# A change to a kernel

A Trainium2 kernel in raw Bass. Each change is traced through the code before it is run; then its result is given, and at the end why.

## The inputs

The reference program's inputs, by name, type and shape:

~~~text
x: float32 [32, 128, 128]
ctx_1024: float32 [32, 77, 128]
mask_BxS2_bk0: bool [32, 77]
L0_attn_qkv_w: float32 [384, 128]
L0_attn_qkv_b: float32 [384]
L0_attn_proj_w: float32 [128, 128]
L0_attn_proj_b: float32 [128]
L0_xattn_rms_scale: float32 [128]
L0_xattn_q_w: float32 [4, 128, 32]
L0_xattn_kv_w: float32 [2, 1, 128, 32]
L0_xattn_out_w: float32 [4, 32, 128]
L0_ffn_clip_x: float32 [1]
L0_ffn_clip_down: float32 [1]
L0_ffn_w_gate: float32 [352, 128]
L0_ffn_w_up: float32 [352, 128]
L0_ffn_w_down: float32 [128, 352]
L1_attn_Wq: float32 [128, 128]
L1_attn_bq: float32 [128]
L1_attn_Wk: float32 [128, 128]
L1_attn_bk: float32 [128]
L1_attn_Wv: float32 [128, 128]
L1_attn_bv: float32 [128]
L1_xattn_ln1_w: float32 [128]
L1_xattn_ln1_b: float32 [128]
L1_xattn_ln2_w: float32 [128]
L1_xattn_ln2_b: float32 [128]
L1_xattn_Wq: float32 [128, 1024]
L1_xattn_Wkv: float32 [128, 2048]
L1_xattn_Wo: float32 [1024, 128]
L1_ffn_attn_mask: bool [512, 512]
L1_ffn_Wg: float32 [128, 16]
L1_ffn_Wq: float32 [16, 128, 64]
L1_ffn_bq: float32 [16, 64]
L1_ffn_Wkv: float32 [16, 128, 128]
L1_ffn_bkv: float32 [16, 128]
L1_ffn_Wo: float32 [16, 64, 128]
L1_ffn_bo: float32 [128]
L1_ffn_ln_g: float32 [128]
L1_ffn_ln_b: float32 [128]
L2_attn_Wq: float32 [128, 128]
L2_attn_Wk: float32 [128, 128]
L2_attn_Wv: float32 [128, 128]
L2_attn_Wo: float32 [128, 128]
L2_attn_bo: float32 [128]
L2_xattn_Wq: float32 [128, 512]
L2_xattn_Wkv: float32 [128, 1024]
L2_xattn_null_kv: float32 [2, 64]
L2_xattn_ln_q_g: float32 [512]
L2_xattn_ln_q_b: float32 [512]
L2_xattn_ln_out_g: float32 [512]
L2_xattn_ln_out_b: float32 [512]
L2_xattn_Wout: float32 [512, 128]
L2_ffn_shared_gate: float32 [256, 128]
L2_ffn_shared_up: float32 [256, 128]
L2_ffn_shared_down: float32 [128, 256]
L2_ffn_gate_w: float32 [8, 128, 256]
L2_ffn_up_w: float32 [8, 128, 256]
L2_ffn_down_w: float32 [8, 256, 128]
L2_ffn_router_w: float32 [8, 128]
L2_ffn_routing_bias: float32 [8]
L3_attn_W_DQ: float32 [128, 32]
L3_attn_b_DQ: float32 [32]
L3_attn_W_UQ: float32 [32, 1024]
L3_attn_b_UQ: float32 [1024]
L3_attn_W_DKV: float32 [128, 32]
L3_attn_b_DKV: float32 [32]
L3_attn_W_UK: float32 [32, 1024]
L3_attn_b_UK: float32 [1024]
L3_attn_W_UV: float32 [32, 1024]
L3_attn_b_UV: float32 [1024]
L3_attn_W_QR: float32 [32, 256]
L3_attn_b_QR: float32 [256]
L3_attn_W_KR: float32 [128, 32]
L3_attn_b_KR: float32 [32]
L3_attn_W_O: float32 [1024, 128]
L3_attn_b_O: float32 [128]
L3_xattn_Wv: float32 [8, 8]
L3_xattn_Wk: float32 [8, 8]
L3_xattn_Wq: float32 [8, 8]
L3_xattn_Wo: float32 [128, 128]
L3_xattn_bo: float32 [128]
L3_ffn_router_w: float32 [8, 128]
L3_ffn_w_gate: float32 [8, 128, 256]
L3_ffn_w_up: float32 [8, 128, 256]
L3_ffn_w_down: float32 [8, 256, 128]
~~~

## The kernel

This version passes the check below. Parts that the changes do not touch are left out, as marked.

~~~python
import numpy as np
from contextlib import ExitStack
import concourse.bass as bass
import concourse.mybir as mybir
F32 = mybir.dt.float32
BF16 = mybir.dt.bfloat16
U8 = mybir.dt.uint8
U32 = mybir.dt.uint32
I32 = mybir.dt.int32
ALU = mybir.AluOpType
ACT = mybir.ActivationFunctionType
AX = mybir.AxisListType
REDUCE_MAX = bass.bass_isa.ReduceOp.max
B, S, D = 32, 128, 128
SC = 77
# ... lines 16 to 19 left out
        self.sem, self.n = scope.semaphore(name), per_step
        scope.signals.append(self)
    def wait(self, eng, t, k):
        eng.wait_ge(self.sem, t * self.n + (k + 1))
# ... lines 24 to 29 left out
        self.passed = self.semaphore("waits_passed")
        return self
    def sb(self, name, shape, dt=F32):
        return self.stack.enter_context(self.nc.sbuf_tensor(f"{self.name}_{name}", shape, dt))
    def ps(self, name, shape, dt=F32):
        return self.stack.enter_context(self.nc.psum_tensor(f"{self.name}_{name}", shape, dt))
    def semaphore(self, name):
        sem = self.nc.alloc_semaphore(f"{self.name}_{name}")
        self.sems.append(sem)
        return sem
    def counter(self, name, per_step=1):
        return Signal(self, name, per_step)
    def begin(self):
        for s in self.signals:
            self.nc.gpsimd.sem_inc(s.sem, 1)
        self.signals.clear()
        self.nc.all_engine_barrier()
# ... lines 47 to 51 left out
def settle(eng, passed):
    eng.sem_inc(passed, 1)
# ... lines 54 to 72 left out
        def _(dve):
            dve.wait_ge(made, 4)
            nc.vector.reduce_sum(c["mask8"][:, :], c["head_mask"][:, :, :], axis=AX.X)
    nc.clear_and_free_semaphores([made])
    nc.all_engine_barrier()
def normalize(nc, c, name, src, P, dstT, stages, scale=None, shift=None, token_out=None,
              loads=None):
# ... lines 80 to 82 left out
    two = len(stages) == 2
# ... lines 84 to 88 left out
        part = sc.sb("factor_parts", [P, 3, G])
# ... lines 90 to 92 left out
        ps = [sc.ps(f"tp{i}", [128, 512]) for i in range(2)]
# ... lines 94 to 129 left out
            def _(sp):
                if loads:
                    loads["dma"](sp)
# ... lines 133 to 237 left out
def attention(nc, c, name, cfg, load, before):
    with Scope(nc, name) as sc:
        b = load(sc)
        start_loads(sc, b, before)
        H, U, TK = cfg["heads"], cfg["units"], cfg["keys"]
        NB, R = 2, min(4, U)
# ... lines 244 to 247 left out
        GP = cfg["proj_groups"]
# ... lines 249 to 253 left out
        post, masked = cfg.get("post"), cfg.get("masked")
        nmax = sc.sb("neg_max", [128, H])
        sums = sc.sb("sums", [128, 2, H])
        rsum = sc.sb("rsum", [128, 2, HU])
        P_sb = sc.sb("probs", [128, R, HU, TK])
        PT_sb = sc.sb("probs_t", [128, 2, HU, KC, 128])
        OT_sb = sc.sb("heads_out_t", [128, 2, WO // 128, 128])
        Sm = sc.sb("masked_scores", [128, NB, HU, TK]) if masked else None
        S_ps = [sc.ps(f"scores{i}", [128, 512]) for i in range(NB)]
        PT_ps = sc.ps("pt", [128, 512])
        O_ps = [sc.ps(f"o{i}", [128, 512]) for i in range(2)]
        pr_ps = [sc.ps(f"proj{i}", [128, 512]) for i in range(2)]
        out_ps = sc.ps("out", [128, 512])
        tile_ready = sc.counter("tile_ready")
        projected = sc.counter("projected", GP)
        proj_copied = sc.counter("proj_copied", GP)
        posted = sc.counter("posted")
        post_part = sc.counter("post_part", 2)
        scored = sc.counter("scored", U)
        mask_part = sc.counter("mask_part", U)
        maxed = sc.counter("maxed", U)
        exped = sc.counter("exped", U)
        turned = sc.counter("turned", U)
        turned_copied = sc.counter("turned_copied", U)
        weighted = sc.counter("weighted", U)
        inverted = sc.counter("inverted", U)
        divided = sc.counter("divided", U)
        piece_copied = sc.counter("piece_copied", NP)
        out_filled = sc.counter("out_filled")
        biased = sc.counter("biased")
        added = sc.counter("added")
        loaded, nloads = b["loaded"], b["loads"]
# ... lines 286 to 309 left out
            def _(pool):
                if "bo" in b:
                    pool.wait_ge(loaded, 16 * nloads)
                def tile_copy(t, s):
                    if not isinstance(t, int) or t >= 2:
                        projected.wait_steps(pool, t - 1)
                    settle(pool, sc.passed)
                    for dst, src in b["tiles"](t, s):
                        last = nc.gpsimd.tensor_copy(dst, src)
                    last.then_inc(tile_ready.sem, 1)
                def slot(t, s, u, first, last):
                    if u == 0 and not last:
                        tile_copy(t + 1, 1 - s)
                    if u == 1 and "bo" in b:
                        settle(pool, sc.passed)
                        nc.gpsimd.tensor_tensor(c["x"][:, t, :], c["x"][:, t, :], b["bo"], ALU.add) \
                            .then_inc(biased.sem, 1)
                steps(pool, lambda: tile_copy(0, 0), slot, lambda: None)
# ... lines 328 to 342 left out
                    cfg["proj"](b, g, s, pr_ps[g % 2]).then_inc(projected.sem, 1)
# ... lines 344 to 350 left out
                    cfg["scores"](b, u, s, S_ps[u % NB]).then_inc(scored.sem, 1)
# ... lines 352 to 379 left out
                        last = nc.tensor.matmul(out_ps[:, 0:128], OT_sb[:, s, m, :], b["wo"](m),
                                                start=(m == 0), stop=(m == n - 1))
# ... lines 382 to 423 left out
                    cfg["copy"](b, g, s, pr_ps[g % 2]).then_inc(proj_copied.sem, 1)
# ... lines 425 to 499 left out
                def add(t):
                    out_filled.wait(dve, t, 1)
                    if "bo" in b:
                        biased.wait(dve, t, 1)
                    settle(dve, sc.passed)
                    xs = c["x"][:, t, :]
                    nc.vector.tensor_tensor(xs, out_ps[:, 0:128], xs, ALU.add).then_inc(added.sem, 1)
# ... lines 507 to 529 left out
def loader(nc, sc, items, name="loaded"):
    loaded = sc.semaphore(name)
# ... lines 532 to 534 left out
    return dict(loaded=loaded, loads=len(items), dma=dma)
def start_loads(sc, b, before):
    sc.begin()
    before(b)
# ... lines 539 to 542 left out
def narrow_heads(nc, c, name, TK, scale, load, before):
    J = 4
    with Scope(nc, name) as sc:
        b = load(sc)
        loaded, nloads = b["loaded"], b["loads"]
        cur = sc.sb("keys_pair", [128, 2, 2 * TK])
# ... lines 549 to 556 left out
        P = sc.sb("probs_t", [TK, 2, 4, J, 128])
        rden = sc.sb("inverse_sums", [128, 2, 128])
        OT = sc.sb("heads_out_t", [128, 2, 128])
        zeroed = sc.semaphore("zeroed")
# ... lines 561 to 575 left out
        S_ps = sc.ps("scores", [128, 2, 512])
        ST_ps = sc.ps("scores_t", [128, 4, 512])
        pr_ps = sc.ps("proj", [128, 512])
        o_ps = sc.ps("o", [128, 512])
        o_at, den_at = o_ps[:, 0:128], o_ps[:, 128:256]
        top_at, out_at = S_ps[:, 0, 0:128], S_ps[:, 1, 0:128]
# ... lines 582 to 586 left out
        v_copied = sc.counter("v_copied")
        scored = sc.counter("scored", 2)
        maxed = sc.counter("maxed", 2)
# ... lines 590 to 592 left out
        exped = sc.counter("exped")
        weighted = sc.counter("weighted")
        inverted = sc.counter("inverted")
        divided = sc.counter("divided")
        out_filled = sc.counter("out_filled")
        biased = sc.counter("biased")
        added = sc.counter("added")
        def has(t, n):
            return not isinstance(t, int) or 0 <= t + n < B
        def steps(eng, before, slot, after):
# ... lines 603 to 612 left out
        with nc.Block() as block:
# ... lines 614 to 619 left out
                    nc.gpsimd.tensor_copy(cur[:, s, :], b["keys"](g)).then_inc(pair_ready.sem, 1)
                def slot(t, i, g):
                    if i % 2 == 0 and has(t, 2):
                        pair_copy(g + 1, 1 - i // 2)
                    settle(pool, sc.passed)
                    nc.gpsimd.tensor_tensor(c["x"][:, t, :], c["x"][:, t, :], b["bo"], ALU.add).then_inc(biased.sem, 1)
                steps(pool, lambda: pair_copy(0, 0), slot, lambda: None)
            @block.tensor
            def _(pe):
# ... lines 629 to 636 left out
                    nc.tensor.matmul(pr_ps[:, 0:256], b["wq"], b["queries"](g), start=True, stop=True)
                    nc.tensor.matmul(pr_ps[:, 256:256 + 2 * TK], b["wk"], cur[:, s, :], start=True, stop=True) \
# ... lines 639 to 646 left out
                def scores(t, i, g, half):
# ... lines 648 to 659 left out
                def turn(t, s):
                    maxed.wait(pe, t, 2)
                    settle(pe, sc.passed)
                    nc.tensor.transpose(top_at, top[:, s, :, :].rearrange("p u r -> p (u r)"), c["ident"][:, :]) \
                        .then_inc(top_turned.sem, 1)
# ... lines 665 to 678 left out
                def weigh(t, i, g, half):
# ... lines 680 to 691 left out
                def output(t, s):
                    divided.wait(pe, t, 1)
                    settle(pe, sc.passed)
                    nc.tensor.matmul(out_at, OT[:, s, :], b["wo"], start=True, stop=True).then_inc(out_filled.sem, 1)
# ... lines 696 to 719 left out
                def after():
# ... lines 721 to 723 left out
                    added.wait_steps(pe, B - 1)
# ... lines 725 to 727 left out
            def _(act):
                act.wait_ge(loaded, 16 * nloads)
# ... lines 730 to 739 left out
                def exps(t, s):
                    t_scored.wait(act, t, 1)
                    if not isinstance(t, int) or t >= 2:
                        weighted.wait(act, t - 2, 1)
                    settle(act, sc.passed)
                    nc.scalar.activation(P[:, s, :, :, :].rearrange("p u j k -> p u (j k)"), ST_ps[0:TK, :, :], ACT.Exp,
                                         scale=scale).then_inc(exped.sem, 1)
                def slot(t, i, g):
                    exps(t, i % 2)
                    if i % 2 == 0 and has(t, 2):
                        q_copy(g + 1, 1 - i // 2, t)
                steps(act, lambda: q_copy(0, 0, 0), slot, lambda: None)
            @block.vector
            def _(dve):
                if "prepare_dve" in b:
                    b["prepare_dve"](dve)
                dve.wait_ge(loaded, 16 * nloads)
# ... lines 757 to 775 left out
                def v_copy(g, s, t):
                    v_projected.wait(dve, g, 1)
                    if not isinstance(t, int) or t >= 2:
                        weighted.wait(dve, t - 2, 1)
# ... lines 780 to 787 left out
                    i.then_inc(v_copied.sem, 1)
                def maxima(t, s, half):
                    scored.wait(dve, t, half + 1)
# ... lines 791 to 793 left out
                    nc.vector.tensor_reduce(top[:, s, 2 * half:2 * half + 2, 0:J],
                                            S_ps[:, :, 0:J * TK].rearrange("p a (j k) -> p a j k", j=J), AX.X, ALU.max) \
                        .then_inc(maxed.sem, 1)
                def top_copy(t, s):
                    top_turned.wait(dve, t, 1)
                    if not isinstance(t, int) or t >= 2:
# ... lines 800 to 802 left out
                def divide(t, s):
                    weighted.wait(dve, t, 1)
                    settle(dve, sc.passed)
                    nc.vector.reciprocal(rden[:, s, :], den_at).then_inc(inverted.sem, 1)
                    inverted.wait(dve, t, 1)
                    if not isinstance(t, int) or t >= 2:
                        out_filled.wait(dve, t - 2, 1)
                    settle(dve, sc.passed)
                    nc.vector.tensor_tensor(OT[:, s, :], o_at, rden[:, s, :], ALU.mult).then_inc(divided.sem, 1)
                def add(t):
                    out_filled.wait(dve, t, 1)
                    biased.wait(dve, t, 1)
                    settle(dve, sc.passed)
                    xs = c["x"][:, t, :]
                    nc.vector.tensor_tensor(xs, out_at, xs, ALU.add).then_inc(added.sem, 1)
                def slot(t, i, g):
                    if has(t, 1):
                        for half in range(2):
                            maxima(t + 1, 1 - i % 2, half)
                        top_copy(t + 1, 1 - i % 2)
                    if has(t, -2):
                        add(t - 2)
                    if has(t, -1):
                        divide(t - 1, 1 - i % 2)
                    if has(t, 2 - i % 2):
                        if i % 2 == 0:
                            k_copy(g + 1, 1 - i // 2, t)
                        else:
                            v_copy(g + 1, 1 - i // 2, t)
                def before():
                    k_copy(0, 0, 0)
                    v_copy(0, 0, 0)
                    for half in range(2):
                        maxima(0, 0, half)
                    top_copy(0, 0)
                def after():
                    divide(B - 1, 1)
                    for t in (B - 2, B - 1):
                        add(t)
                steps(dve, before, slot, after)
def l0_attention(nc, c, T, before):
    def load(sc):
        w = sc.sb("wqkv", [128, 384])
        wo = sc.sb("wo", [128, 128])
        bqk = sc.sb("bqk", [128, 2])
        bv = sc.sb("bv", [128, 2, 128])
        bo = sc.sb("bo", [128, 128])
        qb = T["L0_attn_qkv_b"]
        b = loader(nc, sc, [(w[:, :], T["L0_attn_qkv_w"]), (wo[:, :], T["L0_attn_proj_w"]),
                            (bqk[:, :], qb[0:256].rearrange("(a p) -> p a", p=128)),
                            (bv[:, 0, :], row(qb[256:384]).to_broadcast([128, 128])),
                            (bv[:, 1, :], row(qb[256:384]).to_broadcast([128, 128])),
                            (bo[:, :], row(T["L0_attn_proj_b"]).to_broadcast([128, 128]))])
        b.update(wq=w[:, 0:128], wk=w[:, 128:256], wv=w[:, 256:384], wo=wo[:, :], bo=bo[:, :],
                 bq=bqk[:, 0:1], bk=bqk[:, 1:2], bv=bv[:, :, :].rearrange("p a e -> p (a e)"),
                 queries=lambda g: c["nT"][:, bass.ds(g * 256, 256)], keys=lambda g: c["nT"][:, bass.ds(g * 256, 256)])
        return b
# ... lines 860 to 884 stand in the diff
                 (bits[:, :], T["mask_BxS2_bk0"].rearrange("(a b) k -> a (b k)", a=1).to_broadcast([128, B * SC])),
                 (wq[:, 0, :, :], qw.rearrange("n d h -> d n h"))]
        for half in range(2):
            o, i = slice(16 * half, 16 * half + 16), slice(16 - 16 * half, 32 - 16 * half)
            items.append((wq[:, 1, :, o], qw[:, :, i].rearrange("n d h -> d n h")))
            for n in range(4):
                items.append((wk[:, 1, n, o], kw[0, 0, :, i]))
# ... lines 892 to 952 stand in the diff
    KH = 103
    with Scope(nc, "l1_xattn") as sc:
        wq = sc.sb("wq", [128, 1024])
        wkv = sc.sb("wkv", [128, 2048])
        wo = sc.sb("wo", [128, 8, 128])
        cur = sc.sb("tile", [128, 2, 2 * KH])
        q = sc.sb("q_t", [128, 2, 8, 128])
        k = sc.sb("k_t", [128, 2, 8, NK])
        v = sc.sb("v", [KH, 2, 2, 1024])
        nmax = sc.sb("neg_max", [128, 2, 2, 2])
        sums = sc.sb("sums", [128, 2, 4])
        rsum = sc.sb("rsum", [128, 4, 4])
        P = sc.sb("probs", [128, 4, 4, 2 * KH])
        PT = sc.sb("probs_t", [KH, 2, 2, 512])
        OT = sc.sb("heads_out_t", [128, 2, 8, 128])
        zeroed = sc.semaphore("zeroed")
        b = loader(nc, sc, [(wq[:, :], T["L1_xattn_Wq"]), (wkv[:, :], T["L1_xattn_Wkv"]),
                            (wo[:, :, :], T["L1_xattn_Wo"].rearrange("(m p) d -> p m d", p=128))])
        loaded, nloads = b["loaded"], b["loads"]
        def prepare_pool(pool):
            nc.gpsimd.memset(cur[:, :, NK:2 * KH], 0.0)
            nc.gpsimd.memset(P[:, :, :, NK:2 * KH], 0.0).then_inc(zeroed, 1)
        b["prepare_pool"] = prepare_pool
        start_loads(sc, b, before)
        S_ps = sc.ps("scores", [128, 2, 2, 512])
        PT_ps = sc.ps("pt", [128, 512])
        O_ps = sc.ps("o", [128, 512])
        pr_ps = sc.ps("proj", [128, 2, 512])
        tile_ready = sc.counter("tile_ready")
# ... lines 982 to 984 left out
        v_copied = sc.counter("v_copied", 4)
        scored = sc.counter("scored", 4)
        maxed = sc.counter("maxed", 4)
        exped = sc.counter("exped", 4)
        inverted = sc.counter("inverted", 4)
        divided = sc.counter("divided", 4)
        turned = sc.counter("turned", 8)
        turned_copied = sc.counter("turned_copied", 8)
        weighted = sc.counter("weighted", 4)
        o_copied = sc.counter("o_copied", 4)
        out_filled = sc.counter("out_filled")
        added = sc.counter("added")
        def earlier(t, s, u, lag):
            n = u - lag
            back = -(n // 4)
            if isinstance(t, int) and t - back < 0:
                return None
            return t - back, (s + back) % 2, n % 4
        def live(n):
            return n is not None and (not isinstance(n[0], int) or n[0] < B)
        def steps(eng, before, slot, after):
# ... lines 1006 to 1008 left out
            with eng.Fori(0, (B - 2) // 2) as it:
# ... lines 1010 to 1016 left out
        def has(t, n):
            return not isinstance(t, int) or 0 <= t + n < B
        sc.begin()
        with nc.Block() as block:
            @block.gpsimd
            def _(pool):
                def tile_copy(t, s):
                    if not isinstance(t, int) or t >= 2:
                        v_projected.wait(pool, t - 2, 4)
                    settle(pool, sc.passed)
                    nc.gpsimd.tensor_copy(cur[:, s, 0:SC], c["cT"][:, bass.ds(t * SC, SC)])
                    nc.gpsimd.tensor_copy(cur[:, s, SC:NK], c["nT"][:, bass.ds(t * 128, 128)]).then_inc(tile_ready.sem, 1)
                def divide(t, u):
                    inverted.wait(pool, t, u + 1)
                    settle(pool, sc.passed)
                    nc.gpsimd.tensor_tensor(P[:, u, :, 0:NK], P[:, u, :, 0:NK],
                                            rsum[:, u, :].unsqueeze(2).to_broadcast([128, 4, NK]), ALU.mult) \
                        .then_inc(divided.sem, 1)
                def slot(t, s, u):
                    if u == 0 and has(t, 1):
                        tile_copy(t + 1, 1 - s)
                    n = earlier(t, s, u, 1)
                    if live(n):
                        divide(n[0], n[2])
                steps(pool, lambda: tile_copy(0, 0), slot, lambda: None)
            @block.tensor
            def _(pe):
                pe.wait_ge(loaded, 16 * nloads)
                pe.wait_ge(zeroed, 1)
                def project(t, s, i):
                    bank = pr_ps[:, (i + 1 - s) % 2, :]
                    if i == 0:
                        tile_ready.wait(pe, t, 1)
                        if has(t, -1):
                            v_copied.wait(pe, t - 1, 4)
                    elif i == 1:
                        if not isinstance(t, int) or t >= 3:
                            added.wait(pe, t - 3, 1)
                        elif t >= 1:
                            v_copied.wait(pe, t - 1, 3)
                    elif i < 8:
                        qk_copied.wait(pe, t, i - 1)
                    else:
                        v_copied.wait(pe, t, i - 7)
# ... lines 1061 to 1071 left out
                    else:
                        half, kc = (i - 6) // 2, (i - 6) % 2
# ... lines 1074 to 1076 left out
                def output(t, s):
                    o_copied.wait(pe, t, 4)
                    if has(t, 2):
                        v_copied.wait(pe, t + 2, 3)
                    else:
                        v_copied.wait(pe, B - 1, 4)
                        added.wait_steps(pe, t)
# ... lines 1084 to 1087 left out
                    last.then_inc(out_filled.sem, 1)
                def scores(t, s, u):
                    qk_copied.wait(pe, t, 3 + u)
                    n = earlier(t, s, u, 2)
                    if n:
                        exped.wait(pe, n[0], n[2] + 1)
# ... lines 1094 to 1099 left out
                    last.then_inc(scored.sem, 1)
                def turn(t, u, pair):
                    if pair == 0:
                        divided.wait(pe, t, u + 1)
# ... lines 1104 to 1113 left out
                def weigh(t, s, u):
# ... lines 1115 to 1155 left out
            def _(act):
                act.wait_ge(loaded, 16 * nloads)
                def qk_copy(t, s, i):
# ... lines 1159 to 1162 left out
                    bank = pr_ps[:, (i + 1 - s) % 2, :]
                    if i < 2:
                        last = nc.scalar.activation(q[:, s, 4 * i:4 * i + 4, :].rearrange("p m k -> p (m k)"), bank, ACT.Copy,
                                                    scale=float(HD) ** -0.5)
# ... lines 1167 to 1171 left out
                def exps(t, u, jj):
# ... lines 1173 to 1177 left out
                    for eo in range(2):
                        hh = 2 * jj + eo
                        last = nc.scalar.activation(P[:, u, hh, 0:NK], S_ps[:, u % 2, eo, jj * NK:(jj + 1) * NK], ACT.Exp,
                                                    bias=nmax[:, u % 2, eo, jj:jj + 1],
                                                    accum_out=sums[:, u % 2, hh:hh + 1])
# ... lines 1183 to 1200 left out
            def _(dve):
                def v_copy(t, s, i):
                    half, kc = (i - 6) // 2, (i - 6) % 2
# ... lines 1204 to 1209 left out
                def maxima(t, u):
                    scored.wait(dve, t, u + 1)
                    settle(dve, sc.passed)
                    nc.vector.tensor_reduce(nmax[:, u % 2, :, :], S_ps[:, u % 2, :, 0:2 * NK]
                                            .rearrange("p e (j k) -> p e j k", j=2), AX.X, ALU.max, negate=True) \
                        .then_inc(maxed.sem, 1)
                def invert(t, u):
                    exped.wait(dve, t, u + 1)
                    settle(dve, sc.passed)
                    nc.vector.reciprocal(rsum[:, u, :], sums[:, u % 2, :]).then_inc(inverted.sem, 1)
                def copy_turned(t, u, pair):
# ... lines 1221 to 1226 left out
                def o_copy(t, s, u):
# ... lines 1228 to 1234 left out
                def add(t, s):
                    out_filled.wait(dve, t, 1)
                    settle(dve, sc.passed)
                    xs = c["x"][:, t, :]
                    nc.vector.tensor_tensor(xs, pr_ps[:, 1 - s, 0:128], xs, ALU.add).then_inc(added.sem, 1)
# ... lines 1240 to 1263 left out
def l3_attention(nc, c, T, before):
    H, DK, DC = 8, 128, 32
    DB = DC + 1
    KR = 64
    scale = float(DK + DC) ** -0.5
    with Scope(nc, "l3_prep") as pre:
# ... lines 1270 to 1276 left out
        filled, loaded = pre.semaphore("filled"), pre.semaphore("loaded")
        with Scope(nc, "l3_fold") as sc:
            ups = sc.sb("w_up", [DB, 3, H * DK])
            turned_w = sc.sb("w_up_t", [128, 3, H, DB])
            wo = sc.sb("wo", [128, H, 128])
            bo = sc.sb("bo", [1, 128])
            bias_row = sc.sb("bias_row", [1, 128])
            turned, copied, folded = (sc.semaphore(n) for n in ("turned", "copied", "folded"))
# ... lines 1285 to 1350 left out
            kk = sc.sb("keys", [KR + 32, 2, 128])
# ... lines 1352 to 1354 left out
                        tiles=lambda t, s: [(cur[:, s, :], c["nT"][:, bass.ds(t * 128, 128)])],
# ... lines 1356 to 1358 left out
                nc.tensor.matmul(bank[0:DB, 0:128], wdq[:, :], b["cur"][:, s, :], start=True, stop=True)
                return nc.tensor.matmul(bank[0:KR + 32, 128:256], wdk[:, :], b["cur"][:, s, :], start=True, stop=True)
# ... lines 1361 to 1374 left out
        def scores(b, u, s, bank):
            for j in range(2):
                last = nc.tensor.matmul(bank[:, j * 128:(j + 1) * 128], b["qq"][:, s, 2 * u + j, :], b["kk"][:, s, :],
                                        start=True, stop=True)
            return last
        def weigh(b, h, s, bank, pts):
            r = 32 * (h % 4)
            return nc.tensor.matmul(bank[r:r + 32, (h // 4) * 128:(h // 4 + 1) * 128], b["vb"][:, s, :], pts[0],
                                    start=True, stop=True)
# ... lines 1384 to 1388 left out
def l3_cross_attention(nc, c, T, before):
    H, HD = 16, 8
    def load(sc):
        w = sc.sb("w_heads", [128, 3, 128])
        wo = sc.sb("wo", [128, 128])
# ... lines 1394 to 1396 left out
        mask_made, spread = sc.semaphore("mask_made"), sc.semaphore("weights_spread")
# ... lines 1398 to 1417 left out
        b.update(wq=w[:, 0, :], wk=w[:, 1, :], wv=w[:, 2, :], wo=wo[:, :], bo=bo[:, :], prepare_pool=prepare_pool,
                 prepare_dve=prepare_dve, prepared=(spread, 1),
                 queries=lambda g: c["nT"][:, bass.ds(g * 256, 256)], keys=lambda g: c["cT"][:, bass.ds(g * 2 * SC, 2 * SC)])
# ... lines 1421 to 1443 left out
def route_and_mix(nc, c, T, name, E, sigmoid_first, router, bias, experts, before):
    shared = len(experts) > 1
    NE = E + (1 if shared else 0)
    G, N = 4, B // 4
    with Scope(nc, name) as sc:
# ... lines 1449 to 1452 left out
        cur = sc.sb("tiles", [128, 2, 512])
# ... lines 1454 to 1466 left out
        start_loads(sc, dict(dma=dma), before)
        with Scope(nc, name + "_route") as rt:
# ... lines 1469 to 1479 left out
            index_made, values_ready, top_part, gates_ready, sig_done = (
                rt.semaphore(n) for n in ("index_made", "values_ready", "top_part", "gates_ready", "sig_done"))
# ... lines 1482 to 1484 left out
                def _(pool):
                    nc.gpsimd.iota(iota_i[:, :, :], pattern=[[0, B], [1, E]], base=0, channel_multiplier=0) \
                        .then_inc(index_made, 1)
# ... lines 1488 to 1525 left out
                        nc.vector.tensor_copy(cur[:, 0, :], c["nT"][:, bass.ds(it * 1024, 512)]) \
# ... lines 1527 to 1552 left out
        tile_ready = sc.counter("tile_ready")
# ... lines 1554 to 1557 left out
        weighted = sc.counter("weighted", NE)
        added = sc.counter("added", NE)
# ... lines 1560 to 1564 left out
        def steps(eng, body, last):
            body(0, 0, True)
            with eng.Fori(0, (N - 2) // 2) as it:
                for s in range(2):
                    body(it * 2 + 1 + s, (1 + s) % 2, False)
            body(N - 1, (N - 1) % 2, False)
            last(N - 1, (N - 1) % 2)
# ... lines 1572 to 1579 left out
                    nc.gpsimd.tensor_copy(cur[:, s, :], c["nT"][:, bass.ds(t * 512, 512)]).then_inc(tile_ready.sem, 1)
# ... lines 1581 to 1626 left out
            def _(act):
                def body(t, s, first):
                    for n in range(2 * NE):
                        hidden_done.wait(act, t, n + 1)
                        two_back(h_done, act, t, n)
                        nc.scalar.activation(SG[:, n % 2, :], gu[n % 2][0][:, :], ACT.Silu).then_inc(silu_done.sem, 1)
                steps(act, body, lambda t, s: None)
# ... lines 1634 to 1666 left out
    scale = float(D) ** -0.5
# ... lines 1668 to 1674 left out
        cur = sc.sb("tiles", [128, 2, 512])
# ... lines 1676 to 1678 left out
        Sm = sc.sb("masked", [128, 2, G, 128])
        P = sc.sb("probs", [128, 2, G, 128])
        nmax = sc.sb("neg_max", [128, 2, G])
        sums = sc.sb("sums", [128, 2, G])
# ... lines 1683 to 2262 left out
            def _(pool):
                pool.wait_ge(scaled, 1)
                nc.gpsimd.partition_all_reduce(amax[:, 0:1], mx[:, 0:1], 128, REDUCE_MAX) \
                    .then_inc(all_max, 1)
            @block.scalar
            def _(act):
                act.wait_ge(b["loaded"], 16 * b["loads"])
                nc.scalar.activation(clip[:, :], clip[:, :], ACT.Sigmoid).then_inc(clipped, 1)
# ... lines 2271 to 2386 left out
            def _(pool):
                pool.wait_ge(scaled, 3)
                nc.gpsimd.partition_all_reduce(amax[:, 1:2], mx[:, 0:1], 128, REDUCE_MAX) \
                    .then_inc(all_max, 1)
# ... lines 2391 to 2521 left out
                def _(sp):
                    sp.dma_start(rows.rearrange("(p s) d -> p s d", s=B), tok[:, :, :]).then_inc(stored, 16)
                    sp.wait_ge(stored, 16)
                @block.gpsimd
                def _(pool):
                    nc.gpsimd.iota(iota_i[:, :, :], pattern=[[0, E], [1, B]], base=0, channel_multiplier=0)
                    nc.gpsimd.iota(base_i[:, :], pattern=[[0, 1]], base=0, channel_multiplier=B).then_inc(index_made, 1)
# ... lines 2529 to 2592 left out
                def _(pool):
                    for e in range(E):
                        for k in range(CAP):
                            nc.gpsimd.indirect_dma_start(
                                out=hg[:, e, k, :], out_offset=None, in_=rows,
                                in_offset=bass.IndirectOffsetOnAxis(ap=idx[:, e, k:k + 1], axis=0)).then_inc(gathered[e // GE], 16)
# ... lines 2599 to 2671 left out
                def _(pe):
                    pe.wait_ge(summed, 4)
                    nc.tensor.transpose(s_ps[:, :], att[:, :, :].rearrange("p n e -> p (n e)"), c["ident"][:, :]) \
                        .then_inc(turned, 1)
                    pe.wait_ge(part, 4)
                    nc.tensor.transpose(p_ps[:, :], pt[:, :], c["ident"][0:64, 0:64]).then_inc(back, 1)
                @block.scalar
                def _(act):
                    act.wait_ge(part, 2)
                    nc.scalar.activation(pt[:, :], s_ps[:, :], ACT.Exp, bias=nm[:, 0:1], scale=scale,
                                         accum_out=ssum[:, 0:1]).then_inc(exped, 1)
# ... lines 2683 to 2723 left out
                def _(sp):
                    sp.wait_ge(scattered, 16 * E * CAP)
                    sp.dma_start(tok[:, :, :], rows.rearrange("(p s) d -> p s d", s=B)).then_inc(fetched, 16)
                    sp.wait_ge(fetched, 16)
# ... lines 2728 to 2799 left out
                def _(dve):
                    gain_and_add(dve, nc.vector, part[0], slice(0, 22))
                @block.gpsimd
                def _(pool):
                    gain_and_add(pool, nc.gpsimd, part[1], slice(22, B))
def program(nc, T, out, stop):
    with ExitStack() as keep:
        def sb(name, shape, dt=F32):
            return keep.enter_context(nc.sbuf_tensor(name, shape, dt))
# ... lines 2809 to 2816 left out
            def _(sp):
                sp.dma_start(c["x"][:, :, :], T["x"].rearrange("b s d -> s b d")).then_inc(inputs_in, 16)
                sp.dma_start(c["ctx"][:, :, :], T["ctx_1024"].rearrange("b s d -> s b d")).then_inc(inputs_in, 16)
                sp.wait_ge(inputs_in, 32)
# ... lines 2821 to 2836 left out
                    def _(sp):
                        b["dma"](sp)
                        sp.wait_ge(b["loaded"], 16 * b["loads"])
# ... lines 2840 to 2865 left out
            def _(sp):
                sp.dma_start(out.rearrange("b s d -> s b d"), c["x"][:, :, :]).then_inc(stored, 16)
                sp.wait_ge(stored, 16)
# ... lines 2869 to 2901 left out
~~~

## The check

Each version is built for the chip and then run in the instruction-level simulator with its race detector on. The run must end, and the outputs must be finite and agree with the reference within bounds. A version can fail by a data race, a semaphore race, a deadlock, NaN or inf, wrong values, a read of memory that it has not written, or a refusal by the build. The simulator fills memory that was never written with NaN and refuses most reads of bytes that still belong to an earlier tile.

## Change 1, to the kernel above

~~~diff
--- before.py
+++ after.py
@@ -860,25 +860,31 @@
     narrow_heads(nc, c, "l0_attn", 128, 8.0 ** -0.5, load, before)
 def l0_cross_attention(nc, c, T, before):
     H, HD = 4, 32
-    MASK_FILL, UNBOUNDED = -2.3819763e+38, 3.4028234e+38
+    MASK_FILL, ABOVE = -2.3819763e+38, 3.4028234e+38
     NQK = 128 + SC
-    def load(sc):
+    R = 4
+    with Scope(nc, "l0_xattn") as sc:
         wq = sc.sb("wq", [128, 2, 4, 32])
         wk = sc.sb("wk", [128, 2, 4, 32])
         wv = sc.sb("wv", [128, 32])
         wo = sc.sb("wo", [128, 128])
         rms = sc.sb("rms", [128, 2])
         table = sc.sb("rope", [128, 2, NQK])
-        cur = sc.sb("tile", [128, 2, NQK])
-        raw = sc.sb("raw", [128, 2, NQK])
-        turned = sc.sb("rotated", [128, 2, NQK])
+        cur = sc.sb("context_tile", [128, R, SC])
+        turned = sc.sb("rotated", [128, 2, 2, NQK])
         qk = sc.sb("qk_t", [128, 2, NQK])
-        v = sc.sb("v", [SC, 2, 32])
+        v = sc.sb("v", [SC, R, 32])
         bits = sc.sb("mask_bytes", [128, B * SC], U8)
-        keep = sc.sb("keep", [128, B * SC])
-        fill = sc.sb("fill", [128, B * SC])
+        bound = sc.sb("bound", [128, B * SC])
+        Sm = sc.sb("masked_scores", [128, 2, 2, 2, SC])
+        nmax = sc.sb("neg_max", [128, 2, 4])
+        sums = sc.sb("sums", [128, 2, 4])
+        rsum = sc.sb("rsum", [128, 2, 4])
+        P = sc.sb("probs", [128, 2, 4, SC])
+        PT = sc.sb("probs_t", [SC, 2, 512])
+        OT = sc.sb("heads_out_t", [128, 2, 128])
         scaled = sc.semaphore("weights_scaled")
-        masks = sc.semaphore("masks_ready")
+        table_scaled = sc.semaphore("table_scaled")
         qw, kw = T["L0_xattn_q_w"], T["L0_xattn_kv_w"]
         items = [(wv[:, :], kw[1, 0]), (wo[:, :], T["L0_xattn_out_w"].rearrange("n h d -> (n h) d")),
                  (rms[:, 0:1], column(T["L0_xattn_rms_scale"])), (table[:, :, :], T["rope"]),
@@ -892,61 +898,224 @@
         for n in range(4):
             items.append((wk[:, 0, n, :], kw[0, 0]))
         b = loader(nc, sc, items)
-        def prepare_act(act):
-            nc.scalar.activation(rms[:, 1:2], rms[:, 0:1], ACT.Copy, bias=1.0).then_inc(scaled, 1)
-            act.wait_ge(scaled, 1)
-            for w in (wq[:, :, :, :], wk[:, :, :, :], wv[:, :]):
-                last = nc.scalar.activation(w, w, ACT.Copy, scale=rms[:, 1:2])
-            last.then_inc(scaled, 1)
-        def prepare_dve(dve):
-            dve.wait_ge(b["loaded"], 16 * b["loads"])
-            nc.vector.tensor_copy(keep[:, :], bits[:, :]).then_inc(masks, 1)
-            dve.wait_ge(masks, 1)
-            nc.vector.tensor_scalar(fill[:, :], keep[:, :], -MASK_FILL, MASK_FILL, ALU.mult, ALU.add)
-            nc.vector.tensor_scalar(keep[:, :], keep[:, :], UNBOUNDED, None, ALU.mult).then_inc(masks, 1)
-            dve.wait_ge(masks, 2)
-            nc.vector.tensor_tensor(fill[:, :], fill[:, :], keep[:, :], ALU.add).then_inc(masks, 1)
-            dve.wait_ge(masks, 3)
-        b.update(wq=wq, wk=wk, wv=wv, cur=cur, raw=raw, turned=turned, qk=qk, vb=v, table=table,
-                 prepare_act=prepare_act, prepare_dve=prepare_dve, prepared=(scaled, 2),
-                 tiles=lambda t, s: [(cur[:, s, 0:128], c["nT"][:, bass.ds(t * 128, 128)]),
-                                     (cur[:, s, 128:NQK], c["cT"][:, bass.ds(t * SC, SC)])],
-                 mask=lambda t: (MASK_FILL, fill[:, bass.ds(t * SC, SC)]),
-                 wo=lambda m: wo[:, :])
-        return b
-    def proj(b, g, s, bank):
-        if g == 0:
-            for i in range(2):
-                o = i * NQK
-                nc.tensor.matmul(bank[:, o:o + 128], b["wq"][:, i, :, :].rearrange("p n h -> p (n h)"),
-                                 b["cur"][:, s, 0:128], start=True, stop=True)
-                last = nc.tensor.matmul(bank[:, o + 128:o + NQK], b["wk"][:, i, :, :].rearrange("p n h -> p (n h)"),
-                                        b["cur"][:, s, 128:NQK], start=True, stop=True)
-            return last
-        return nc.tensor.matmul(bank[0:SC, 0:32], b["cur"][:, s, 128:NQK], b["wv"][:, :], start=True, stop=True)
-    def copy(b, g, s, bank):
-        if g == 0:
-            return nc.scalar.activation(b["raw"][:, :, :], bank[:, 0:2 * NQK], ACT.Copy)
-        return nc.scalar.activation(b["vb"][:, s, :], bank[0:SC, 0:32], ACT.Copy)
-    def post(dve, b, t, s, part, posted):
-        for i in range(2):
-            last = nc.vector.tensor_tensor(b["turned"][:, i, :], b["raw"][:, i, :], b["table"][:, i, :], ALU.mult)
-        last.then_inc(part.sem, 1)
-        part.wait(dve, t, 1)
-        nc.vector.tensor_tensor(b["qk"][:, s, :], b["turned"][:, 0, :], b["turned"][:, 1, :], ALU.add) \
-            .then_inc(part.sem, 1)
-        part.wait(dve, t, 2)
-        nc.vector.tensor_scalar(b["qk"][:, s, 0:128], b["qk"][:, s, 0:128], float(HD) ** -0.5, None, ALU.mult) \
-            .then_inc(posted.sem, 1)
-    def scores(b, u, s, bank):
-        r = slice(32 * u, 32 * u + 32)
-        return nc.tensor.matmul(bank[:, 0:SC], b["qk"][r, s, 0:128], b["qk"][r, s, 128:NQK], start=True, stop=True)
-    def weigh(b, h, s, bank, pts):
-        return nc.tensor.matmul(bank[32 * h:32 * h + 32, 0:128], b["vb"][:, s, :], pts[0], start=True, stop=True)
-    attention(nc, c, "l0_xattn", dict(weigh_lag=3, heads=H, units=4, keys=SC, dv=HD, proj_groups=2, weigh=weigh,
-                                      v_groups=(1,), post_slot=1, schedule=[[("p", 0)], [], [], [("p", 1), ("o", 0)]],
-                                      key_chunks=[(0, SC)], proj=proj, copy=copy, scores=scores, post=post,
-                                      masked=True, unit_heads=lambda u: [u]), load, before)
+        loaded, nloads = b["loaded"], b["loads"]
+        start_loads(sc, b, before)
+        S_ps = sc.ps("scores", [128, 2, 2, 512])
+        PT_ps = sc.ps("pt", [128, 512])
+        o_ps = sc.ps("o", [128, 512])
+        pr_ps = sc.ps("proj", [128, 2, 512])
+        o_at, out_at = o_ps[:, 0:128], o_ps[:, 128:256]
+        tile_ready = sc.counter("tile_ready")
+        projected = sc.counter("projected")
+        rotated = sc.counter("rotated")
+        v_copied = sc.counter("v_copied")
+        posted = sc.counter("posted")
+        scored = sc.counter("scored")
+        masked = sc.counter("masked")
+        maxed = sc.counter("maxed")
+        exped = sc.counter("exped")
+        inverted = sc.counter("inverted")
+        divided = sc.counter("divided")
+        prob_turned = sc.counter("prob_turned")
+        prob_copied = sc.counter("prob_copied")
+        weighted = sc.counter("weighted")
+        o_copied = sc.counter("o_copied")
+        out_filled = sc.counter("out_filled")
+        added = sc.counter("added")
+        def has(t, n):
+            return not isinstance(t, int) or 0 <= t + n < B
+        def steps(eng, slot):
+            for t in range(-2, 4):
+                slot(t, t % 4)
+            with eng.Fori(1, B // 4 - 1) as it:
+                for i in range(4):
+                    slot(it * 4 + i, i)
+            for t in range(B - 4, B + 3):
+                slot(t, t % 4)
+        sc.begin()
+        with nc.Block() as block:
+            @block.gpsimd
+            def _(pool):
+                def tile_copy(t, r):
+                    if has(t, -R):
+                        projected.wait(pool, t - R, 1)
+                    settle(pool, sc.passed)
+                    nc.gpsimd.tensor_copy(cur[:, r, :], c["cT"][:, bass.ds(t * SC, SC)]).then_inc(tile_ready.sem, 1)
+                def join(t, s):
+                    rotated.wait(pool, t, 1)
+                    if has(t, -2):
+                        scored.wait(pool, t - 2, 1)
+                    settle(pool, sc.passed)
+                    nc.gpsimd.tensor_tensor(qk[:, s, :], turned[:, s, 0, :], turned[:, s, 1, :], ALU.add) \
+                        .then_inc(posted.sem, 1)
+                def divide(t, s):
+                    inverted.wait(pool, t, 1)
+                    settle(pool, sc.passed)
+                    nc.gpsimd.tensor_tensor(P[:, s, :, :], P[:, s, :, :],
+                                            rsum[:, s, :].unsqueeze(2).to_broadcast([128, 4, SC]), ALU.mult) \
+                        .then_inc(divided.sem, 1)
+                def slot(t, i):
+                    if has(t, 3):
+                        tile_copy(t + 3, (i + 3) % 4)
+                    if has(t, 2):
+                        join(t + 2, i % 2)
+                    if has(t, 0):
+                        divide(t, i % 2)
+                tile_copy(0, 0)
+                steps(pool, slot)
+            @block.tensor
+            def _(pe):
+                pe.wait_ge(loaded, 16 * nloads)
+                pe.wait_ge(scaled, 2)
+                def project(t, i, s):
+                    tile_ready.wait(pe, t, 1)
+                    if has(t, -2):
+                        v_copied.wait(pe, t - 2, 1)
+                    settle(pe, sc.passed)
+                    for half in range(2):
+                        o = half * NQK
+                        nc.tensor.matmul(pr_ps[:, s, o:o + 128], wq[:, half, :, :].rearrange("p n h -> p (n h)"),
+                                         c["nT"][:, bass.ds(t * 128, 128)], start=True, stop=True)
+                        nc.tensor.matmul(pr_ps[:, s, o + 128:o + NQK], wk[:, half, :, :].rearrange("p n h -> p (n h)"),
+                                         cur[:, i, :], start=True, stop=True)
+                    nc.tensor.matmul(pr_ps[0:SC, s, 2 * NQK:2 * NQK + 32], cur[:, i, :], wv[:, :], start=True, stop=True) \
+                        .then_inc(projected.sem, 1)
+                def scores(t, s):
+                    posted.wait(pe, t, 1)
+                    if has(t, -2):
+                        masked.wait(pe, t - 2, 1)
+                    settle(pe, sc.passed)
+                    for h in range(4):
+                        r = slice(32 * h, 32 * h + 32)
+                        j = h // 2
+                        last = nc.tensor.matmul(S_ps[:, s, h % 2, j * SC:(j + 1) * SC], qk[r, s, 0:128], qk[r, s, 128:NQK],
+                                                start=True, stop=True)
+                    last.then_inc(scored.sem, 1)
+                def turn(t, s):
+                    divided.wait(pe, t, 1)
+                    if has(t, -1):
+                        prob_copied.wait(pe, t - 1, 1)
+                    settle(pe, sc.passed)
+                    for h in range(4):
+                        last = nc.tensor.transpose(PT_ps[0:SC, h * 128:(h + 1) * 128], P[:, s, 2 * (h % 2) + h // 2, :],
+                                                   c["ident"][:, :])
+                    last.then_inc(prob_turned.sem, 1)
+                def weigh(t, i, s):
+                    prob_copied.wait(pe, t, 1)
+                    v_copied.wait(pe, t, 1)
+                    if has(t, -1):
+                        o_copied.wait(pe, t - 1, 1)
+                    if has(t, -2):
+                        added.wait(pe, t - 2, 1)
+                    settle(pe, sc.passed)
+                    for h in range(4):
+                        last = nc.tensor.matmul(o_at[32 * h:32 * h + 32, :], v[:, i, :], PT[:, s, h * 128:(h + 1) * 128],
+                                                start=True, stop=True)
+                    last.then_inc(weighted.sem, 1)
+                def output(t, s):
+                    o_copied.wait(pe, t, 1)
+                    settle(pe, sc.passed)
+                    nc.tensor.matmul(out_at, OT[:, s, :], wo[:, :], start=True, stop=True).then_inc(out_filled.sem, 1)
+                def slot(t, i):
+                    if has(t, 1):
+                        scores(t + 1, (i + 1) % 2)
+                    if has(t, 2):
+                        project(t + 2, (i + 2) % 4, i % 2)
+                    if has(t, -2):
+                        weigh(t - 2, (i + 2) % 4, i % 2)
+                    if has(t, -3):
+                        output(t - 3, (i + 1) % 2)
+                    if has(t, -1):
+                        turn(t - 1, (i + 1) % 2)
+                steps(pe, slot)
+            @block.scalar
+            def _(act):
+                act.wait_ge(loaded, 16 * nloads)
+                nc.scalar.activation(rms[:, 1:2], rms[:, 0:1], ACT.Copy, bias=1.0).then_inc(scaled, 1)
+                act.wait_ge(scaled, 1)
+                for w in (wq[:, :, :, :], wk[:, :, :, :], wv[:, :]):
+                    last = nc.scalar.activation(w, w, ACT.Copy, scale=rms[:, 1:2])
+                last.then_inc(scaled, 1)
+                def exps(t, s):
+                    maxed.wait(act, t, 1)
+                    if has(t, -2):
+                        prob_turned.wait(act, t - 2, 1)
+                    settle(act, sc.passed)
+                    for h in range(4):
+                        last = nc.scalar.activation(P[:, s, h, :], Sm[:, s, h // 2, h % 2, :], ACT.Exp,
+                                                    bias=nmax[:, s, h:h + 1], accum_out=sums[:, s, h:h + 1])
+                    last.then_inc(exped.sem, 1)
+                def slot(t, i):
+                    if has(t, 0):
+                        exps(t, i % 2)
+                steps(act, slot)
+            @block.vector
+            def _(dve):
+                dve.wait_ge(loaded, 16 * nloads)
+                nc.vector.tensor_scalar(table[:, :, 0:128], table[:, :, 0:128], float(HD) ** -0.5, None, ALU.mult)
+                nc.vector.tensor_scalar(bound[:, :], bits[:, :], ABOVE, MASK_FILL, ALU.mult, ALU.add) \
+                    .then_inc(table_scaled, 1)
+                dve.wait_ge(table_scaled, 1)
+                def rotate(t, i, s):
+                    projected.wait(dve, t, 1)
+                    if has(t, -2):
+                        posted.wait(dve, t - 2, 1)
+                    settle(dve, sc.passed)
+                    nc.vector.tensor_tensor(turned[:, s, :, :].rearrange("p a k -> p (a k)"), pr_ps[:, s, 0:2 * NQK],
+                                            table[:, :, :].rearrange("p a k -> p (a k)"), ALU.mult).then_inc(rotated.sem, 1)
+                    if has(t, -R):
+                        weighted.wait(dve, t - R, 1)
+                    settle(dve, sc.passed)
+                    nc.vector.tensor_copy(v[:, i, :], pr_ps[0:SC, s, 2 * NQK:2 * NQK + 32]).then_inc(v_copied.sem, 1)
+                def maxima(t, s):
+                    scored.wait(dve, t, 1)
+                    if has(t, -2):
+                        exped.wait(dve, t - 2, 1)
+                    settle(dve, sc.passed)
+                    nc.vector.tensor_tensor(Sm[:, s, :, :, :],
+                                            S_ps[:, s, :, 0:2 * SC].rearrange("p e (j k) -> p e j k", j=2),
+                                            c_bound(t), ALU.min).then_inc(masked.sem, 1)
+                    masked.wait(dve, t, 1)
+                    settle(dve, sc.passed)
+                    nc.vector.tensor_reduce(nmax[:, s, :], Sm[:, s, :, :, :].rearrange("p e j k -> p (e j) k"), AX.X, ALU.max,
+                                            negate=True).then_inc(maxed.sem, 1)
+                def c_bound(t):
+                    return bound[:, bass.ds(t * SC, SC)].unsqueeze(1).unsqueeze(1).to_broadcast([128, 2, 2, SC])
+                def invert(t, s):
+                    exped.wait(dve, t, 1)
+                    settle(dve, sc.passed)
+                    nc.vector.reciprocal(rsum[:, s, :], sums[:, s, :]).then_inc(inverted.sem, 1)
+                def copy_turned(t, s):
+                    prob_turned.wait(dve, t, 1)
+                    if has(t, -2):
+                        weighted.wait(dve, t - 2, 1)
+                    settle(dve, sc.passed)
+                    nc.vector.tensor_copy(PT[:, s, :], PT_ps[0:SC, :]).then_inc(prob_copied.sem, 1)
+                def o_copy(t, s):
+                    weighted.wait(dve, t, 1)
+                    if has(t, -1):
+                        out_filled.wait(dve, t - 1, 1)
+                    settle(dve, sc.passed)
+                    nc.vector.tensor_copy(OT[:, s, :], o_at).then_inc(o_copied.sem, 1)
+                def add(t):
+                    out_filled.wait(dve, t, 1)
+                    settle(dve, sc.passed)
+                    xs = c["x"][:, t, :]
+                    nc.vector.tensor_tensor(xs, out_at, xs, ALU.add).then_inc(added.sem, 1)
+                def slot(t, i):
+                    if has(t, 1):
+                        maxima(t + 1, (i + 1) % 2)
+                    if has(t, 2):
+                        rotate(t + 2, (i + 2) % 4, i % 2)
+                    if has(t, -2):
+                        o_copy(t - 2, i % 2)
+                    if has(t, -3):
+                        add(t - 3)
+                    if has(t, -1):
+                        copy_turned(t - 1, (i + 1) % 2)
+                    if has(t, 0):
+                        invert(t, i % 2)
+                steps(dve, slot)
 def l1_cross_attention(nc, c, T, before):
     H, HD = 16, 64
     NK = SC + 128
~~~

### Trace

1. Hunks in order.
   - Hunk 1 renames `UNBOUNDED` to `ABOVE` and replaces the loader function by a direct `Scope`. It drops `raw`, `keep` and `fill`. It adds `bound`, `Sm`, `nmax`, `sums`, `rsum`, `P`, `PT`, `OT` and a four-slot `cur` and `v`.
   - Hunk 2 drops the `attention(...)` call and writes the four engine streams out. PSUM: `S_ps` 4 banks, `PT_ps` 1, `o_ps` 1 (holding `o_at` and `out_at`), `pr_ps` 2. There are seventeen counters and a new `steps`.

2. Space. PSUM is 4+1+1+2 = 8 banks, exactly the eight available. A projection row ends at 2*205+32 = 442 of 512 words, so it stays in one bank. In SBUF, `keep` and `fill` (2*9856 bytes) give way to one `bound` of 9856, and the buffers of `attention` go too, so growth is not a concern.

3. Loop bounds. `range(-2, 4)`, then `Fori(1, 7)` gives t = 4..27, then `range(28, 35)`. Each t from -2 to 34 runs once. Inside the loop `has` is always true: at t=4 the deepest look back is step 0 (`added` of weigh(2), `weighted` of rotate... as t-2 = 2); at t=27 the furthest ahead is tile 30. `it * 4 + i` keeps t%4 = i, so the slots `(i + 3) % 4` and `(i + 2) % 4` agree with t+3, t+2 and t-2.

4. Is anything used before it is prepared? `pe.wait_ge(scaled, 2)` follows the last weight scaling on ScalarE, a strict FIFO. `dve.wait_ge(table_scaled, 1)` follows both `tensor_scalar` operations. `c["nT"]` is now read directly by TensorE; nothing printed in this scope writes it. Tile 0 of `cur` comes from `tile_copy(0, 0)`, and tile 1 at t=-2 with r=(2+3)%4=1.

5. Mask values. `bits * ABOVE + MASK_FILL` is about 1.02e38 for bit 1 and -2.38e38 for bit 0, both finite in fp32. `ALU.min` therefore leaves an allowed score and replaces a forbidden one. The HD^-0.5 factor moves to `table[:, :, 0:128]`, both halves, which scales exactly the q columns.

6. Is the head order preserved? Head h goes to S_ps column group (e=h%2, j=h//2). `exps` fills P index p from Sm (e=p//2, j=p%2), and `turn` reads index `2 * (h % 2) + h // 2`. For h=1 that is 2, i.e. e=1, j=0: correct. For h=2 it is 1, i.e. e=0, j=1: correct. `nmax` uses the flattened "(e j)", the same index.

7. Operands. `rotate` has one PSUM input and one SBUF input; so do the `ALU.min` and the `add`. Pool touches only SBUF. Transposes are fp32, [128,77] to [77,128].

8. Buffer reuse. `turned[s]` is rewritten after `posted(t-2)`. `qk[s]` is rewritten after `scored(t-2)`, `Sm` and `nmax` after `exped(t-2)`, and `P` after `prob_turned(t-2)`. `sums` and `rsum` follow through inverted, divided and prob_turned. `v[i]` waits for `weighted(t-4)`, `cur[r]` for `projected(t-4)`, `PT` for `weighted(t-2)`. `pr_ps[s]` waits for `v_copied(t-2)`, whose copy comes after the rotation on the same in-order engine. All ordered.

9. Can VectorE and TensorE meet in the `o_ps` bank? weigh(x) waits for `o_copied(x-1)` and `added(x-2)`. TensorE then does output(x-1), and `o_copy(x)` waits for `out_filled.wait(dve, t - 1, 1)`, so it reads only after that write. The next write, weigh(x+1), waits for `o_copied(x)` and `added(x-1)`. That shuts both directions. The four `o_at` writes differ by column tile, on disjoint partitions with K=77, which the PSUM page of the Trainium skill allows in one bank.

10. Deadlock? In slot t TensorE needs only results of slot t-1 or earlier of VectorE and Pool, among them `posted(t+1)`, `tile_ready(t+2)`, `divided(t-1)`, `prob_copied(t-2)`, `o_copied(t-3)`, `added(t-4)`. VectorE in slot t needs TensorE's slot t in TensorE's own order, and `exped(t)`, which needs `maxed(t)` from slot t-1. Pool needs VectorE's slot t. There is no cycle, also at t=-2, where only project(0), rotate(0), join(0) and tile_copy(1) act. Within the Block each counter has one incrementing engine.

11. The score matmuls remain. `r = slice(32 * h, 32 * h + 32)` puts the operands of head h on partitions 32h, so K=32 and the four matmuls lie in four row tiles (0, 32, 64, 96). Outputs: h=0 and h=2 go to `S_ps[:, s, 0, ...]`, columns 0:77 and 77:154; h=1 and h=3 go to `S_ps[:, s, 1, ...]`. So row tiles 0 and 64 share one bank on all 128 partitions, as do 32 and 96. Does anything order h=0 before h=2? The loop has no wait between the four, and only the last increments `scored`.

12. Does issue order suffice? The TensorE page of the Trainium skill says matmuls in distinct row groups run concurrently, with starts about 4 ns apart. Its PSUM page says different row tiles may not access the same bank at the same time, that software must synchronise them, and that such writes raise a collision even though matmuls complete in program order. The columns are disjoint, but the hazard goes by bank and quadrant. Putting h=1 between h=0 and h=2 delays h=2 by only a few nanoseconds against a 128-column stream.

13. Comparison with the passing code. The removed `scores` gave each unit its own `S_ps[u % NB]`, one row tile per bank at a time. In `l1_xattn` bank `eo` holds heads of equal parity with HD = 64; its matmul lines are left out. The new layout keeps two banks for four row tiles.

14. Weighing. Values, slots, semaphores and cross-engine bank use close. The one fault is the unordered pair of row tiles in each score bank, present at every step from scores(0). What remains uncertain is whether the checker treats same-queue matmuls of different row tiles as unordered. The forecast is a PSUM bank conflict between heads 0 and 2 at the first scores; should that not be reported, the version would be expected to pass.

Verdict before the run: it fails with a data race (chance of passing: 42 in 100).

### Result

The version failed with a data race.

~~~text
PsumBankConflict: PSUM bank conflict (core 0): PE WRITE(l0_xattn_scores) and the earlier PE WRITE(l0_xattn_scores) both use PSUM bank 0, partitions 0-31, and nothing orders them: the earlier instruction is PE instruction #2406 and engine PE is only synchronized with PE instructions through #2405. PSUM collision: two Tensor Engine matmuls from different row tiles (stationary operands at SBUF partitions 0 and 64, tiling mode 32x128) write the same PSUM bank quadrant (partitions 0-127 and 0-127) without ordering. The PE array runs different row tiles of one tiling mode concurrently; on trn2 this is NRT error 1004 (PSUM_COLLISION) at 4 or more fp32 columns per matmul and silently wrong sums at 1-2 columns.
Prior Instruction I-3213 :  PE Matmult out=[dt.float32@l0_xattn_scores_set:[[2048, 128], [1, 77]]] in=[dt.float32@l0_xattn_qk_t_set+128:[[410, 32], [1, 77]], dt.float32@l0_xattn_qk_t_set:[[410, 32], [1, 128]]] start_tensor_calc=True stop_tensor_calc=True tile_size=(32, 128) tile_position=(0, 0) 
Current Instruction I-3215 :  PE Matmult out=[dt.float32@l0_xattn_scores_set+77:[[2048, 128], [1, 77]]] in=[dt.float32@l0_xattn_qk_t_set+26368:[[410, 32], [1, 77]], dt.float32@l0_xattn_qk_t_set+26240:[[410, 32], [1, 128]]] start_tensor_calc=True stop_tensor_calc=True tile_size=(32, 128) tile_position=(64, 0) 
~~~

## Trying a fix

Steps 11 and 12 found it: I-3213 is head 0 at row tile 0, I-3215 head 2 at row tile 64 (qk offset 26368 = 64*410+128), both in bank 0. PE #2406 is never awaited. Heads 0 and 1 must complete before heads 2 and 3.

~~~diff
--- before.py
+++ after.py
@@ -917,4 +917,5 @@
         inverted = sc.counter("inverted")
         divided = sc.counter("divided")
+        half_scored = sc.counter("half_scored")
         prob_turned = sc.counter("prob_turned")
         prob_copied = sc.counter("prob_copied")
@@ -991,4 +992,8 @@
                         last = nc.tensor.matmul(S_ps[:, s, h % 2, j * SC:(j + 1) * SC], qk[r, s, 0:128], qk[r, s, 128:NQK],
                                                 start=True, stop=True)
+                        if h == 1:
+                            last.then_inc(half_scored.sem, 1)
+                            half_scored.wait(pe, t, 1)
+                            settle(pe, sc.passed)
                     last.then_inc(scored.sem, 1)
                 def turn(t, s):
~~~

Head 1 completes after head 0, so the wait on its increment puts both first writes before heads 2 and 3. Each bank then has one row tile in flight, and the two heads of a pair use different banks. The new counter rises once per step, on TensorE only, so it adds no cycle and no uncounted increment. PSUM is unchanged and one semaphore is added. A fault hidden behind the first score step is the remaining risk. Chance of passing: 85 in 100.

The patched version failed with a data race.

~~~text
PsumBankConflict: PSUM bank conflict (core 0): PE WRITE(l0_xattn_o) and the earlier DVE READ(l0_xattn_o) both use PSUM bank 5, partitions 0-31, and nothing orders them: the earlier instruction is DVE instruction #720 and engine PE is only synchronized with DVE instructions through #719. Two engines may not access one 2048-byte PSUM bank within the same 32-partition quadrant at the same time, reads included and whether or not their bytes overlap (here partitions 0-127 on DVE and 0-127 on PE): the bank is one single-ported RAM per partition and the hardware does not arbitrate. On trn2 the NEFF runs to completion and NRT reports TRAINIUM_NC_ERROR_TYPE_PSUM_COLLISION (NRT_EXEC_COMPLETED_WITH_ERR, code 1004), a colliding read can return corrupted data and a colliding Activation or DVE write is mostly dropped; measured for every pairing of a PE write, an Activation read or write and a DVE read or write in one block, clean across quadrants and across banks. Order the two with a semaphore wait, or put them on different banks. (neuron-cc's scheduler fences such pairs, in a pass concourse does
~~~

### A second try, on top of the first

The first fault is gone: the scores pass, and a conflict it hid now shows in the `o_ps` bank. The instruction's step is not printed, but the waits leave one gap. Ordinarily `output(x)` follows `weigh(x + 1)`, which waits for `added(x - 1)`. At t=34 `has(t, -2)` is false, so no weigh runs, and `output(31)` waits only for `o_copied(31)`. VectorE's slot 33 ran `o_copy(31)` and then `add(30)`, the adjacent pair that #719 and #720 fit. `add(30)` reads `out_at` while `output(31)` may overwrite it. Step 9 relied on a next weigh that the last step lacks. `output` itself must wait for `added(t - 1)`; that covers the tail without a special case. The other PSUM rewrites carry their own waits.

~~~diff
--- before.py
+++ after.py
@@ -1020,4 +1020,6 @@
                 def output(t, s):
                     o_copied.wait(pe, t, 1)
+                    if has(t, -1):
+                        added.wait(pe, t - 1, 1)
                     settle(pe, sc.passed)
                     nc.tensor.matmul(out_at, OT[:, s, :], wo[:, :], start=True, stop=True).then_inc(out_filled.sem, 1)
~~~

`output(31)` now follows `add(30)`, the last read of `out_at` before its write. Elsewhere the preceding `weigh(t + 1)` already waits for the same count, so the added wait changes no order there. VectorE issues `add(t - 1)` one slot earlier, and that needs only `out_filled(t - 1)`, so no cycle arises. No memory or semaphore is added. A later phase or a value error could still be hidden, but every bank reuse here now closes. Chance of passing: 90 in 100.

The patched version passed the check.

The run confirms both repairs together: the pair wait in `scores`, tested alone as far as the second conflict, and the `added` wait in `output`. By the rules below the patch removes both faults; no chip run is shown. It gives up overlap between heads 0/1 and 2/3 but keeps both score buffers. "PE #2406 is never awaited" is false: later steps await it through `scored`; within the step no head waited for it, and head 2 writes the same bank from another row tile. "Heads 0 and 1 must complete before heads 2 and 3" asks for more than the rule does: head 0 must complete before head 2, and head 1 before head 3. No further place to mend shows in the printed lines.

## Why change 1 failed

The first rule, in the PSUM page of the Trainium skill and in the message, is that different row tiles of one tiling mode may not write one bank and quadrant at the same time; disjoint columns and issue order do not help. The first kernel's `scores` used `S_ps[u % NB]`, with units 0 and 2 also in one bank; what separated them is in left-out lines.

The second rule, from the same page, is that TensorE may not write a bank and quadrant while VectorE reads it, so a guard that stands in a neighbouring operation fails where a loop's tail skips that operation. The first kernel kept `O_ps` and `out_ps` in separate banks; its wait before the rewrite of `out_ps` is likely in left-out lines.

A chip would be harmed: page and message give error 1004 from 4 columns up for the row tiles, and here there are 77. The second conflict raises the same error, can corrupt the read, and here the write also targets the bytes being read.

The trace in hindsight. The forecast of a bank conflict between heads 0 and 2 was right. Steps 11 and 12 decided it. The result settles step 14's doubt: the checker does treat same-queue matmuls of different row tiles of one tiling mode as unordered where they write one bank and quadrant.

Step 14's "The one fault" is false, and so is its claim that cross-engine bank use closes. Step 9's "That shuts both directions" holds only while a next weigh exists; the patched version needed a wait in `output` as well.

Step 12 is false in "a 128-column stream": the moving operand is `qk[r, s, 128:NQK]`, 205 - 128 = 77 columns; 128 is the stationary width. Step 13 is false in "gave each unit its own `S_ps[u % NB]`": with four units and `NB` = 2, units 0 and 2 share a bank. Its "one row tile per bank at a time" rests on left-out lines.

To carry over. When a change packs the outputs of several small-K matmuls into one PSUM bank, list each one's start partition in SBUF: different row tiles of one tiling mode whose outputs share a quadrant of the bank need separate banks, or a wait or an explicit drain between them, even on one queue with disjoint columns. Then trace the last steps of the pipeline: a wait borrowed from a neighbouring operation vanishes where that operation is skipped.
